# A change to a kernel

A Trainium2 kernel in raw Bass. Each change is traced through the code before it is run; then its result is given, and at the end why.

## The inputs

From the reference program:

~~~python
kernel_name = 'mk_sandwich_d2_jaxref_r4_fe0d1c'
~~~

The reference program's inputs, by name, type and shape:

~~~text
L0_attn_X: float32 [8, 512, 256]
L0_attn_Wq: float32 [512, 256]
L0_attn_Wk: float32 [512, 256]
L0_attn_Wv: float32 [512, 256]
L0_attn_Wo: float32 [256, 512]
L0_attn_lq1: float32 [16, 16]
L0_attn_lk1: float32 [16, 16]
L0_attn_lq2: float32 [16, 16]
L0_attn_lk2: float32 [16, 16]
L0_attn_rms_scale: float32 [32]
L0_ffn_wqkv: float32 [2, 256, 1536]
L0_ffn_q_scale: float32 [2, 64]
L0_ffn_k_scale: float32 [2, 64]
L0_ffn_wo: float32 [2, 512, 256]
L0_ffn_ln_g: float32 [2, 256]
L0_ffn_ln_b: float32 [2, 256]
L0_ffn_w1: float32 [2, 256, 1364]
L0_ffn_b1: float32 [2, 1364]
L0_ffn_w2: float32 [2, 682, 256]
L0_ffn_b2: float32 [2, 256]
L1_attn_Wqk_t: float32 [256, 256]
L1_attn_Wv_t: float32 [256, 256]
L1_attn_Wo_t: float32 [256, 256]
L1_attn_tau_t: float32 [16, 1, 1]
L1_attn_Wqk_c: float32 [256, 256]
L1_attn_Wv_c: float32 [256, 256]
L1_attn_Wo_c: float32 [256, 256]
L1_attn_tau_c: float32 [8, 1, 1]
L1_attn_ln1_w: float32 [256]
L1_attn_ln1_b: float32 [256]
L1_attn_ln2_w: float32 [256]
L1_attn_ln2_b: float32 [256]
L1_attn_gamma1: float32 [256]
L1_attn_gamma2: float32 [256]
L1_ffn_gate_w: float32 [256, 8]
L1_ffn_w1: float32 [8, 256, 512]
L1_ffn_b1: float32 [8, 512]
L1_ffn_ln1_g: float32 [8, 512]
L1_ffn_ln1_b: float32 [8, 512]
L1_ffn_w2: float32 [8, 512, 256]
L1_ffn_b2: float32 [8, 256]
L1_ffn_ln_g: float32 [256]
L1_ffn_ln_b: float32 [256]
~~~

## The kernel

This version passes the check below. Parts that the changes do not touch are left out, as marked.

~~~python
import concourse.bass as bass
from concourse import mybir
from contextlib import ExitStack
fp32 = mybir.dt.float32
fp32r = mybir.dt.float32r
bf16 = mybir.dt.bfloat16
ALU = mybir.AluOpType
ACT = mybir.ActivationFunctionType
AX = mybir.AxisListType
B, N, D = 8, 512, 256
P = 128
NT = N // P
KD = D // P
EPS = 1e-5
class Stage:
    def __init__(self, nc, name, side):
# ... lines 17 to 23 stand in the diff
        return Signal(self.ctx, self.nc, self.name + name, per_batch)
    def close(self):
        self.ctx.close()
        self.nc.clear_and_free_semaphores(self.ctx.semaphores)
        self.nc.all_engine_barrier()
class Signal:
    def __init__(self, ctx, nc, name, per_batch):
        self.sem = nc.alloc_semaphore(name=name)
        ctx.semaphores.append(self.sem)
        self.per_batch = per_batch
    def at(self, b, k):
        b, ahead = b if isinstance(b, tuple) else (b, 0)
        return b * self.per_batch + (ahead * self.per_batch + k)
def standing_wait(eng, sem, value, passed):
    eng.wait_ge(sem, value)
    eng.sem_inc(passed, 1)
class Order:
    def __init__(self, eng, steps, b):
        self.eng, self.steps, self.b, self.n = eng, steps, b, 0
    def __call__(self, ins, standing=None):
        self.n += 1
        ins.then_inc(self.steps.sem, 1)
        self.eng.wait_ge(self.steps.sem, self.steps.at(self.b, self.n))
        if standing is not None:
            self.eng.sem_inc(standing, 1)
    def close(self):
        assert self.n == self.steps.per_batch, f"{self.n} links in a batch"
def row_stats(nc, link, srcs, stats, mv, passed):
    for t, src in enumerate(srcs):
        last = nc.vector.bn_stats(stats[:, t, :], src)
    link(last, standing=passed)
    for t in range(len(srcs)):
        last = nc.vector.bn_aggr(mv[:, t, :], stats[:, t, :])
    return last
class InverseRoots:
    def __init__(self, ctx, nc, name, per_batch):
# ... lines 60 to 64 left out
        self.ready = Signal(ctx, nc, name + "_ready", per_batch)
    def step(self, pool, b, k, out, src, eps, neg_half):
# ... lines 67 to 69 left out
        self.nc.gpsimd.tensor_tensor(out, out, neg_half, ALU.pow).then_inc(self.ready.sem, 1)
    def wait(self, eng, b, k):
        eng.wait_ge(self.ready.sem, self.ready.at(b, k + 1))
# ... lines 73 to 76 left out
def differential_attention(nc, side, ident, x_dram, out_dram, normed_dram, wq, wk, wv, wo, lam_vecs, rms_scale, con):
    H, DH, M = 16, 16, 2
    D2 = M * DH * H
    HV = M * DH
# ... lines 81 to 83 left out
    HG = H // G
    TILES = J * 2 * M
    K_ALL = 4 * DH
    SLOTS = 8
# ... lines 88 to 112 left out
    sb, signal, ctx = own.sb, own.flag, own.ctx
    def run(following):
# ... lines 115 to 120 left out
        packed_qk = sb("packed_qk", [P, 2, SLOTS, M, N], fp32r)
# ... lines 122 to 129 left out
        wq_sb, wk_sb = sb("wq", [P, KD, M, H, DH]), sb("wk", [P, KD, M, H, DH])
# ... lines 131 to 180 left out
        y_psum, y_copied, y_ready = signal("y_psum", NT), signal("y_copied", NT), signal("y_ready")
        half_made, filled = signal("half_made"), signal("filled")
# ... lines 183 to 185 left out
        roots_in = InverseRoots(ctx, nc, "a_roots_in", 1)
# ... lines 187 to 192 left out
        def batches(eng, before, body, drain):
# ... lines 194 to 210 left out
        def _(sp):
# ... lines 212 to 219 left out
            def pack(b, hd):
                slot, j, r = hd % SLOTS, hd // HJ, DH * (hd % HJ)
                for n, pair in enumerate((slice(0, 3, 2), slice(0, 4, 3), slice(1, 3, 1), slice(1, 4, 2))):
                    sp.dma_start(packed_qk[DH * n:DH * (n + 1), :, slot, :, :].bitcast(fp32),
                                 halves[r:r + DH, pair, j, :, :].bitcast(fp32)).then_inc(packed[slot].sem, 16)
            def pack_next(b, heads):
                for hd in heads:
# ... lines 227 to 235 left out
            def store(b):
                sp.wait_ge(y_ready.sem, y_ready.at(b, 1))
# ... lines 238 to 261 left out
            def drain(b):
                sp.wait_ge(normed_stored.sem, normed_stored.at(b, 0))
                following.ahead_sync(sp)
# ... lines 265 to 269 left out
        def _(pool):
# ... lines 271 to 279 left out
            def norm_in(b):
                roots_in.step(pool, b, 0, rstd[:, :], mv[:, :, 1], EPS, neg_half[:, :, 0])
            def norm_input(b, tiles):
                if 0 in tiles:
                    standing_wait(pool, roots_in.ready.sem, roots_in.ready.at(b, 1), passed_pool.sem)
# ... lines 285 to 289 left out
            def norm_sum(b):
                standing_wait(pool, roots_sum.ready.sem, roots_sum.ready.at(b, 1), passed_pool.sem)
# ... lines 292 to 295 left out
            def add_residual(b):
                standing_wait(pool, res_loaded.sem, res_loaded.at(b, 16), passed_pool.sem)
                standing_wait(pool, y_normed.sem, y_normed.at(b, 1), passed_pool.sem)
                nc.gpsimd.tensor_tensor(x_res[:, :, :], x_res[:, :, :], y[:, :, :], ALU.add).then_inc(y_ready.sem, 1)
# ... lines 300 to 324 left out
            def before():
                norm_in(0)
                pool.wait_ge(roots_in.ready.sem, 1)
                nc.gpsimd.memset(packed_qk[K_ALL:K_ALL + 32, 0, :, :, :].bitcast(fp32), 0.0)
                nc.gpsimd.memset(packed_qk[K_ALL:K_ALL + 32, 1, :, :, :].bitcast(fp32), 1.0).then_inc(filled.sem, 1)
                pool.wait_ge(filled.sem, 1)
                nc.gpsimd.memset(v[:, :, :, :], 0.0).then_inc(filled.sem, 1)
                pool.wait_ge(filled.sem, 2)
                nc.gpsimd.memset(v[:, :, :, HV:HV + 1], 1.0).then_inc(filled.sem, 1)
                pool.wait_ge(filled.sem, 3)
                nc.gpsimd.memset(mask[:, 0:(NT - 1) * P], 0.0).then_inc(filled.sem, 1)
                pool.wait_ge(filled.sem, 4)
            batches(pool, before, body, lambda b: body(b, (-1,)))
        @block.tensor
        def _(pe):
# ... lines 340 to 395 left out
            def scores(b, hd, k):
# ... lines 397 to 400 left out
                for n, m in enumerate(maps):
                    last = nc.tensor.matmul(out[:, n * keys:(n + 1) * keys],
                                            packed_qk[0:K_ALL + 1, 0, slot, m, i * P:(i + 1) * P],
                                            packed_qk[0:K_ALL + 1, 1, slot, m, 0:keys], start=True, stop=True)
                last.then_inc(scores_ready.sem, 1)
            def scores_again(b, hd, k, live):
# ... lines 407 to 415 left out
                for c, m, at in UNITS_T[k]:
                    cols = N - c * P
                    last = nc.tensor.matmul(ps_again[u % 3][:, at:at + cols],
                                            packed_qk[0:K_ALL + 3, 1, slot, m, c * P:(c + 1) * P],
                                            packed_qk[0:K_ALL + 3, 0, slot, m, c * P:N], start=True, stop=True)
# ... lines 421 to 475 left out
            def before():
# ... lines 477 to 480 left out
                pe.wait_ge(filled.sem, 4)
# ... lines 482 to 487 left out
        def _(act):
# ... lines 489 to 520 left out
            def exp(b, hd, k, live):
# ... lines 522 to 527 left out
                nc.scalar.activation(probs_of(hd, k), ps_again[u % 3][:, :], ACT.Exp, scale=DH ** -0.5)\
# ... lines 529 to 543 left out
            def pack_maximum(b, p):
                act.wait_ge(max_low.sem, max_low.at(b, p + 1))
                slot = 2 * p % SLOTS
                for half in range(2):
                    row = K_ALL + 1 + half
                    act.dma_start(packed_qk[row:row + 1, 0, slot:slot + 2, :, :].bitcast(fp32),
# ... lines 550 to 574 left out
            def before():
# ... lines 576 to 579 left out
                act.wait_ge(filled.sem, 4)
# ... lines 581 to 585 left out
        def _(dve):
            def input_stats(b, t):
# ... lines 588 to 590 left out
                if t == NT - 1:
                    last.then_inc(x_linked.sem, 1)
                    standing_wait(dve, x_linked.sem, x_linked.at(b, 1), roots_in.passed_dve.sem)
                    for t in range(NT):
                        last = nc.vector.bn_aggr(mv[:, t, :], stats[:, t, :])
                    last.then_inc(roots_in.given.sem, 1)
# ... lines 597 to 653 left out
            def sum_stats(b, t):
                if t == 0:
                    dve.wait_ge(y_ready.sem, y_ready.at(b, 1))
# ... lines 657 to 707 left out
            def set_up():
# ... lines 709 to 715 left out
                nc.vector.tensor_reduce(lam_s[:, :, :], lam_pr.rearrange("p n (h d) -> p n h d", d=DH),
                                        AX.X, ALU.add).then_inc(setup_order.sem, 1)
                nc.vector.tensor_scalar(rms_col[:, :], rms_col[:, :], (1 - LAMBDA_INIT) * (2 * DH) ** 0.5, None,
# ... lines 719 to 726 left out
            def before():
                for t in range(NT):
                    input_stats(0, t)
                roots_in.wait(dve, 0, 0)
# ... lines 731 to 737 left out
                dve.wait_ge(filled.sem, 4)
# ... lines 739 to 745 left out
def window_attention(nc, side, ident, x_dram, out_dram, layer, w, con):
    H, DH = 8, 64
    INNER = H * DH
# ... lines 749 to 770 left out
    sb, signal, ctx = own.sb, own.flag, own.ctx
# ... lines 772 to 777 left out
    scale, crossed_scale = sb("scale", [P, 2, DH]), sb("crossed_scale", [P, 2, DH])
# ... lines 779 to 787 left out
    def ahead_sync(sp):
        sp.dma_start(x_in[:, :, :], x_v[0]).then_inc(x_loaded.sem, 16)
        for dst, src in first:
            sp.dma_start(dst, src).then_inc(first_in.sem, 16)
    def run(following):
# ... lines 793 to 806 left out
        cos, sin = sb("cos", [P, 2, NT, DH]), sb("sin", [P, 2, NT, DH])
# ... lines 808 to 816 left out
        tables_in, weights_in, made, made_pool = signal("tables_in"), signal("weights_in"), signal("made"), signal("made_pool")
# ... lines 818 to 830 left out
        y_psum, y_ready = signal("y_psum", 2), signal("y_ready", 2)
# ... lines 832 to 836 left out
        def batches(eng, before, body, drain):
            before()
            body(0, (0, 1))
            with eng.Fori(1, B - 1) as b:
# ... lines 841 to 845 left out
        def _(sp):
# ... lines 847 to 851 left out
            def load_next(b, following):
                standing_wait(sp, hT_psum.sem, hT_psum.at(b, KD), passed.sem)
                sp.dma_start(x_in[:, :, :], x_v[following]).then_inc(x_loaded.sem, 16)
# ... lines 855 to 859 left out
            def store(after):
                b = after - 1
                standing_wait(sp, y_ready.sem, y_ready.at(after, 0), passed.sem)
# ... lines 863 to 880 left out
            following.ahead_sync(sp)
            standing_wait(sp, y_ready.sem, y_ready.at(B, 0), passed.sem)
            sp.dma_start(out_v[B - 1], following.handed[:, :, :]).then_inc(following.arrived.sem, 16)
        @block.gpsimd
        def _(pool):
            nc.gpsimd.memset(hT[:, 1, 0:1], 0.0)
            nc.gpsimd.memset(neg_half[:, :], -0.5).then_inc(made_pool.sem, 1)
            pool.wait_ge(made_pool.sem, 1)
            def normalise_heads(b, n):
# ... lines 890 to 895 left out
                heads = rope[:, n, :].rearrange("p (h d) -> p h d", d=DH)
                nc.gpsimd.tensor_tensor(heads, heads, inv_norm[:, n, :].unsqueeze(2).to_broadcast([P, H, DH]),
# ... lines 898 to 918 left out
            following.ahead_gpsimd(pool)
        @block.tensor
        def _(pe):
            def bank_free(b, kind, n, live):
# ... lines 923 to 938 left out
                elif last == "y":
                    pe.wait_ge(y_ready.sem, y_ready.at(b, k + 1))
# ... lines 941 to 982 left out
            def scores(b, s, live):
# ... lines 984 to 995 left out
                for i in range(2):
                    t = 2 * half + i
                    keys = slice(max(t - 1, 0) * P, (t + 1) * P)
                    for r in range(2):
                        rows = slice(DH * r, DH * (r + 1))
# ... lines 1001 to 1015 left out
            def weigh(b, j, prior):
# ... lines 1017 to 1023 left out
                for c in (0, 2, 1, 3):
                    cols = min(W, N - c * P)
                    for r in range(2):
                        hd = 2 * j + r
                        last = nc.tensor.matmul(ps_o[DH * r:DH * (r + 1), c * P:c * P + cols],
                                                v[:, c, hd * DH:(hd + 1) * DH], probsT[:, r, c * W:c * W + cols],
# ... lines 1030 to 1070 left out
        def _(act):
            act.wait_ge(made_pool.sem, 1)
# ... lines 1073 to 1156 left out
        def _(dve):
            dve.wait_ge(first_in.sem, 16 * len(first))
            dve.wait_ge(tables_in.sem, 16 * len(tables))
            for c in range(2):
                for table, factor in ((cos, scale), (sin, crossed_scale)):
                    last = nc.vector.tensor_tensor(table[:, c, :, :], table[:, c, :, :],
                                                   factor[:, c, :].unsqueeze(1).to_broadcast([P, NT, DH]), ALU.mult)
            last.then_inc(made.sem, 1)
            dve.wait_ge(made.sem, 1)
            def rotate(b, n, first):
                t, c = n // 2, n % 2
                ps = bank("q", n)
                src = ps[:, :].rearrange("p (h s d) -> p h s d", s=2, d=DH // 2)
                straight = rope[:, n, :].rearrange("p (h d) -> p h d", d=DH)
                across = crossed[:, n % 2, :].rearrange("p (h s d) -> p h s d", s=2, d=DH // 2)
# ... lines 1172 to 1174 left out
                nc.vector.tensor_tensor(straight, ps[:, :].rearrange("p (h d) -> p h d", d=DH),
                                        cos[:, c, t, :].unsqueeze(1).to_broadcast([P, H, DH]), ALU.mult)
                for half in range(2):
                    last = nc.vector.tensor_tensor(
                        across[:, :, half, :], src[:, :, 1 - half, :],
                        sin[:, c, t, 32 * half:32 * half + 32].unsqueeze(1).to_broadcast([P, H, DH // 2]), ALU.mult)
                last.then_inc(qk_read.sem, 1)
                nc.vector.tensor_reduce(ss[:, n, :], sq[:, n % 2, :].rearrange("p (h d) -> p h d", d=DH), AX.X,
# ... lines 1183 to 1190 left out
            def add_residual(after, half):
# ... lines 1192 to 1196 left out
                out = following.handed if isinstance(after, int) and after == B else out_sb
                nc.vector.tensor_tensor(out[:, 2 * half:2 * half + 2, :], x_res[:, 2 * half:2 * half + 2, :],
                                        bank("y", half)[:, :].rearrange("p (t d) -> p t d", d=D), ALU.add)\
                  .then_inc(y_ready.sem, 1)
# ... lines 1201 to 1234 left out
            def drain(b):
                step(b, 0, (-1,))
                following.ahead_vector(dve)
# ... lines 1238 to 1241 left out
    own.ahead_sync, own.run = ahead_sync, run
    return own
def gated_ffn(nc, side, ident, y_dram, x_dram, out_dram, layer, w, con, cleared=None):
    HID = 682
# ... lines 1246 to 1249 left out
    LAST = layer == 1
    own = Stage(nc, f"f{layer}_", side)
    sb, signal, ctx = own.sb, own.flag, own.ctx
# ... lines 1253 to 1268 left out
    weights_in, made_pool = signal("weights_in"), signal("made_pool")
    loaded, stored = signal("loaded", 3 * 16), signal("stored", 16)
    y_res_in, x_res_in = signal("y_res_in", 16), signal("x_res_in", 16)
    hn_ready, y_taken, y_ready = signal("hn_ready"), signal("y_taken"), signal("y_ready")
# ... lines 1273 to 1276 left out
    roots_in, in_order = InverseRoots(ctx, nc, f"f{layer}_roots_in", 1), signal("in_order")
# ... lines 1278 to 1285 left out
    part = lambda c: min(P, HID - c * P)
    loads = []
    for lo, n, at in ((0, 0, 0), (HID, 1, G_AT)):
# ... lines 1289 to 1305 left out
    def ahead_sync(sp):
        load(sp, 0)
        with nc.allow_non_contiguous_dma(reason="a few small vectors, once"):
            for dst, src in loads:
                sp.dma_start(dst, src).then_inc(weights_in.sem, 16)
        sp.dma_start(y_res[:, :, :], y_v[0]).then_inc(y_res_in.sem, 16)
        if LAST:
            sp.dma_start(x_res[:, :, :], x_v[0]).then_inc(x_res_in.sem, 16)
    def ahead_gpsimd(pool):
# ... lines 1315 to 1318 left out
        nc.gpsimd.memset(neg_half[:, :], -0.5).then_inc(made_pool.sem, 1)
        pool.wait_ge(made_pool.sem, 1)
        roots_in.step(pool, 0, 0, rstd[:, :], mv[:, :, 1], EPS, neg_half[:, :])
    def take_stats(dve, b):
        dve.wait_ge(loaded.sem, loaded.at(b, 3 * 16))
        row_stats(nc, Order(dve, in_order, b), [shifted[:, t, :] for t in range(NT)], stats, mv,
                  roots_in.passed_dve.sem).then_inc(roots_in.given.sem, 1)
    def norm_input(dve, b):
        roots_in.wait(dve, b, 0)
        for t in range(NT):
            last = normalise(nc, hn[:, t, :], shifted[:, t, :], mv, rstd, t)
        last.then_inc(hn_ready.sem, 1)
    def ahead_vector(dve):
        dve.wait_ge(made_pool.sem, 1)
        take_stats(dve, 0)
        norm_input(dve, 0)
    def run(following):
        ps_a = [ctx.enter_context(nc.psum_tensor(f"f{layer}_ps_a{i}", [P, N], fp32)) for i in range(2)]
        ps_g = [ctx.enter_context(nc.psum_tensor(f"f{layer}_ps_g{i}", [P, N], fp32)) for i in range(2)]
        ps_t = [ctx.enter_context(nc.psum_tensor(f"f{layer}_ps_t{i}", [P, N], fp32)) for i in range(2)]
        ps_y = ctx.enter_context(nc.psum_tensor(f"f{layer}_ps_y", [P, NT, D], fp32))
        block = ctx.enter_context(nc.Block())
        @block.sync
        def _(sp):
            def store(b):
                sp.wait_ge(y_ready.sem, y_ready.at(b, 1))
                if b == B - 1:
                    sp.dma_start(out_v[b], following.handed[:, :, :]).then_inc(following.arrived.sem, 16)
                    return
                sp.dma_start(out_v[b], out_sb[:, :, :]).then_inc(stored.sem, 16)
                sp.wait_ge(stored.sem, stored.at(b, 16))
            if cleared is not None:
                lists = cleared[0:B * B * N, :].rearrange("(b p r u) d -> b p r (u d)", b=B, p=P, u=8)
            def clear(b):
                if cleared is not None:
                    sp.dma_start(lists[b], zeros[:, :].unsqueeze(1).to_broadcast([P, B * N // P // 8, 8 * (D + 2)]))\
                      .then_inc(zeros_out.sem, 16)
            for b in range(B):
                if b == 1:
                    sp.wait_ge(arrived.sem, 16)
                if b + 1 < B:
# ... lines 1360 to 1365 stand in the diff
                if b + 1 < B:
                    sp.wait_ge(y_taken.sem, y_taken.at(b, 1))
                    if not LAST:
                        store(b)
# ... lines 1370 to 1376 stand in the diff
        @block.gpsimd
        def _(pool):
            def norm_output(b):
                roots.step(pool, b, 0, rstd_y[:, :], mv_y[:, :, 1], EPS, neg_half[:, :])
                pool.wait_ge(roots.ready.sem, roots.ready.at(b, 1))
                out = following.handed if b == B - 1 else out_sb
                if b >= 1:
                    pool.wait_ge(stored.sem, stored.at(b - 1, 16))
                for t in range(NT):
                    last = nc.gpsimd.tensor_scalar(out[:, t, :], yn[:, t, :], mv_y[:, t, 0:1], rstd_y[:, t:t + 1],
                                                   ALU.subtract, ALU.mult)
                last.then_inc(normed.sem, 1)
                pool.wait_ge(normed.sem, normed.at(b, 1))
                pool.wait_ge(x_res_in.sem, x_res_in.at(b, 16))
                nc.gpsimd.tensor_tensor(out[:, :, :], out[:, :, :], x_res[:, :, :], ALU.add).then_inc(y_ready.sem, 1)
            for b in range(B):
                if LAST and b >= 1:
# ... lines 1394 to 1404 stand in the diff
            if LAST:
                norm_output(B - 1)
        @block.tensor
        def _(pe):
            pe.wait_ge(weights_in.sem, 16 * len(loads))
            def turn_input(b):
                pe.wait_ge(hn_ready.sem, hn_ready.at(b, 1))
                for k in range(KD):
                    for t in range(NT):
                        last = nc.tensor.transpose(ps_t[k][:, t * P:(t + 1) * P], hn[:, t, k * P:(k + 1) * P],
                                                   ident[:, :])
                    last.then_inc(hT_psum.sem, 1)
            def hidden(b, c):
                if c >= 2:
                    pe.wait_ge(gated_ready.sem, gated_ready.at(b, c - 1))
                elif b >= 1:
                    pe.wait_ge(gated_ready.sem, gated_ready.at(b - 1, CK - 1 + c))
                if c == CK - 1:
                    for k in range(KD):
                        last = nc.tensor.matmul(ps_a[c % 2][0:G_AT + REST, :], w1_rest[:, k, :], hT[:, k, :],
                                                start=k == 0, stop=k == KD - 1)
                    last.then_inc(a_psum.sem, 1)
                    return
                for ps, lo, done in ((ps_g, HID, g_psum), (ps_a, 0, a_psum)):
                    for k in range(KD):
                        last = nc.tensor.matmul(ps[c % 2][:, :], w1[:, k, lo + c * P:lo + (c + 1) * P], hT[:, k, :],
                                                start=k == 0, stop=k == KD - 1)
                    last.then_inc(done.sem, 1)
            turn_input(0)
            for b in range(B):
                pe.wait_ge(hT_ready.sem, hT_ready.at(b, KD))
                for c in range(CK):
                    hidden(b, c)
                if b + 1 < B:
                    turn_input(b + 1)
                if b >= 1:
                    pe.wait_ge(y_taken.sem, y_taken.at(b - 1, 1))
                for c in range(CK):
                    m = part(c)
# ... lines 1444 to 1478 left out
        def _(dve):
# ... lines 1480 to 1482 left out
                          roots.passed_dve.sem).then_inc(roots.given.sem, 1)
            def multiply(b, c):
                m = part(c)
                dve.wait_ge(gelu_ready.sem, gelu_ready.at(b, c + 1))
                dve.wait_ge(a_psum.sem, a_psum.at(b, c + 1))
                if b >= 1:
                    dve.wait_ge(y_psum.sem, y_psum.at(b - 1, 1))
                nc.vector.scalar_tensor_tensor(gated[0:m, c, :], ps_a[c % 2][0:m, :], b1[0:m, 0, c:c + 1],
                                               gelu[0:m, c % 2, :], ALU.add, ALU.mult).then_inc(gated_ready.sem, 1)
            def add_output(b):
                dve.wait_ge(y_psum.sem, y_psum.at(b, 1))
                dve.wait_ge(biased.sem, biased.at(b, 1))
                if LAST:
                    if b >= 1:
                        dve.wait_ge(normed.sem, normed.at(b - 1, 1))
                    nc.vector.tensor_tensor(yn[:, :, :], y_res[:, :, :], ps_y[:, :, :], ALU.add).then_inc(y_taken.sem, 1)
                    dve.wait_ge(y_taken.sem, y_taken.at(b, 1))
                else:
                    if b >= 1:
                        dve.wait_ge(stored.sem, stored.at(b - 1, 16))
                    out = following.handed if b == B - 1 else out_sb
                    nc.vector.tensor_tensor(out[:, :, :], y_res[:, :, :], ps_y[:, :, :], ALU.add).then_inc(y_ready.sem, 1)
                    dve.wait_ge(y_ready.sem, y_ready.at(b, 1))
                    dve.sem_inc(y_taken.sem, 1)
            for b in range(B):
                for c in range(CK):
                    multiply(b, c)
                    if c == 0 and LAST and b >= 1:
                        output_stats(b - 1)
                    if c == 1 and b + 1 < B:
                        take_stats(dve, b + 1)
                    if c == 3 and b + 1 < B:
                        norm_input(dve, b + 1)
                    if c == 4:
                        dve.wait_ge(y_res_in.sem, y_res_in.at(b, 16))
# ... lines 1518 to 1524 stand in the diff
                output_stats(B - 1)
        own.close()
    own.ahead_sync, own.ahead_vector, own.ahead_gpsimd, own.run = ahead_sync, ahead_vector, ahead_gpsimd, run
    return own
def diffusion_attention(nc, side, ident, x_dram, out_dram, w, con):
    H, DH = 16, 16
    CH, CDH = 8, 32
    ROWS = 32
    HG = P // ROWS
    G = H // HG
    GS = HG * NT
    STEPS = H * NT
    CHUNKS = STEPS // HG
    LAG = 22
    K_ALL = 4 * DH + 4
    C = float(DH) ** -0.5
    CC = float(N) ** -0.5
    EXTRA = {0: [("m", 3, -1)], 2: [("q", 2, 0)], 7: [("q", 3, 0)], 10: [("t", 2, -1)], 12: [("n", 1, 0)],
             13: [("o", 0, -1)], 16: [("m", 0, 0)], 26: [("v", 1, 0), ("t", 3, -1)], 27: [("o", 1, -1)],
             28: [("h", 0, 1)], 29: [("y", 0, -1)], 30: [("y", 1, -1)], 31: [("h", 1, 1)], 32: [("m", 1, 0)],
             33: [("q", 0, 1)], 37: [("g", 0, -1)], 38: [("g", 1, -1)], 39: [("q", 1, 1)], 40: [("c", 0, -1)],
             42: [("c", 1, -1), ("t", 0, 0)], 44: [("r", 0, -1)], 45: [("w", 0, -1)], 46: [("d", 0, -1)],
             47: [("w", 1, -1)], 48: [("m", 2, 0)], 50: [("n", 0, 1)], 51: [("x", 0, -1)], 53: [("z", 0, -1)],
             54: [("z", 1, -1)], 58: [("t", 1, 0)], 60: [("v", 0, 1)]}
    AFTER_EXP = {1: [("m", 3, -1)], 3: [("q", 2, 0)], 4: [("k", 2, 0)], 8: [("s", 2, -1), ("q", 3, 0)],
                 9: [("k", 3, 0)], 13: [("n", 1, 0)], 14: [("o", 0, -1)], 17: [("m", 0, 0)], 24: [("s", 3, -1)],
                 27: [("v", 1, 0)], 28: [("o", 1, -1)], 29: [("h", 0, 1)], 32: [("h", 1, 1)], 33: [("m", 1, 0)],
                 34: [("q", 0, 1)], 35: [("k", 0, 1)], 38: [("g", 0, -1)], 39: [("g", 1, -1)], 40: [("s", 0, 0)],
                 41: [("c", 0, -1), ("q", 1, 1)], 42: [("k", 1, 1)], 43: [("c", 1, -1)], 46: [("w", 0, -1)],
                 48: [("w", 1, -1), ("e", 0, -1)], 49: [("m", 2, 0)], 51: [("n", 0, 1)], 52: [("x", 0, -1)],
                 56: [("s", 1, 0)], 61: [("v", 0, 1)]}
    BEFORE_MAX = {2: [("m", 3, -1)], 11: [("t", 2, -1)], 18: [("m", 0, 0)], 27: [("t", 3, -1)], 30: [("y", 0, -1)],
                  31: [("y", 1, -1)], 34: [("m", 1, 0)], 43: [("t", 0, 0)], 45: [("r", 0, -1)], 47: [("l", 0, -1)],
                  50: [("m", 2, 0), ("f", 0, -1)], 54: [("z", 0, -1)], 55: [("z", 1, -1)], 59: [("t", 1, 0)]}
    AFTER_MAX = {5: [("q", 2, 0)], 10: [("q", 3, 0)], 14: [("n", 1, 0)], 15: [("i", 0, 1)], 16: [("i", 1, 1)],
                 17: [("i", 2, 1)], 18: [("i", 3, 1)], 31: [("a", 0, -1)], 32: [("a", 1, -1)], 34: [("g", 0, -1)],
                 36: [("q", 0, 1)], 43: [("q", 1, 1)], 52: [("n", 0, 1)], 55: [("b", 0, -1)], 56: [("b", 1, -1)]}
    RING = 4
    RING_USES, HELD_USES = [], []
    for s in range(STEPS):
        RING_USES.append(("s", s, 0))
        for use in EXTRA.get(s, ()):
            (HELD_USES if use[0] in "qnr" else RING_USES).append(use)
    RING_USES += [("free", 0, 0)] * (-len(RING_USES) % RING)
    AT = {use[:2]: n for uses in (RING_USES, HELD_USES) for n, use in enumerate(uses)}
    def ref(b, d):
        if isinstance(b, int):
            return b + d
        return (b[0], b[1] + d) if isinstance(b, tuple) else (b, d)
    own = Stage(nc, "c_", side)
    sb, signal, ctx = own.sb, own.flag, own.ctx
    x_v = x_dram.rearrange("b (t p) d -> b p t d", p=P)
    out_v = out_dram.rearrange("b (t p) d -> b p t d", p=P)
    handed, arrived = sb("handed", [P, NT, D]), signal("arrived", 16)
    own.handed, own.arrived = handed, arrived
    x_in, hn = sb("x_in", [P, NT, D]), sb("hn", [P, NT, D])
    packed_qk, v = sb("packed_qk", [P, 2, H, N], fp32r), sb("v", [P, NT, H, ROWS])
    wqk_in, wqk = sb("wqk_in", [P, KD, H, DH]), sb("wqk", [P, KD, H, 2, DH])
    ln = sb("ln", [P, 4, KD])
    q_scale = sb("q_scale", [P, G])
    tau_n, n_sign, n_take = sb("tau_n", [16, 2]), sb("n_sign", [16, 2]), sb("n_take", [16, 2])
    rows, ones = sb("rows", [P, 4]), sb("ones", [P, P])
    neg_norm, neg_half = sb("neg_norm", [P, 2, 16]), sb("neg_half", [P, NT])
    stats_in, mv_in, rstd_in = sb("stats_in", [P, NT, 6]), sb("mv_in", [P, NT, 2]), sb("rstd_in", [P, NT])
    var_in, rstd_both = sb("var_in", [P, NT]), sb("rstd_both", [P, NT])
    wv, wo = sb("wv", [P, KD, D]), sb("wo", [P, KD, D])
    wqc, wvc, woc = sb("wqc", [P, KD, D]), sb("wvc", [P, KD, D]), sb("woc", [P, KD, D])
    gamma = sb("gamma", [P, 2, D])
    tau_c = sb("tau_c", [P, KD])
    block_mask = sb("block_mask", [P, P])
    first_in, rest_in, made, made_pool = signal("first_in"), signal("rest_in"), signal("made"), signal("made_pool")
# ... lines 1596 to 1601 stand in the diff
    for n, name in enumerate(("ln1_w", "ln1_b", "ln2_w", "ln2_b")):
        first.append((ln[:, n, :], column(w[name])))
    per_group = w["tau_t"].rearrange("(j r) a c -> r (j a c)", r=HG)
    for r in range(HG):
        first.append((q_scale[ROWS * r:ROWS * r + ROWS, :], per_group[r].partition_broadcast(ROWS)))
    per_half = w["tau_t"].rearrange("(f j r) a c -> j r (f a c)", j=2, r=HG)
    for j in range(2):
        for half in range(2):
            at = 8 * j + HG * half
            first.append((tau_n[at:at + HG, :], per_half[j]))
    first.append((rows[:, :], con["rows"]))
    first.append((neg_norm[:, :, :], con["neg_norm"]))
    rest = []
    for dst, src in ((wv, w["Wv_t"]), (wo, w["Wo_t"]), (wqc, w["Wqk_c"]), (wvc, w["Wv_c"]), (woc, w["Wo_c"])):
        rest.append((dst[:, :, :], src.rearrange("(k p) n -> p k n", p=P)))
    for n in (1, 2):
        rest.append((gamma[:, n - 1, :], w[f"gamma{n}"].partition_broadcast(P)))
    per_group = w["tau_c"].rearrange("(j r) a c -> r (j a c)", r=HG)
    for r in range(HG):
        rest.append((tau_c[CDH * r:CDH * r + CDH, :], per_group[r].partition_broadcast(CDH)))
    rest.append((block_mask[:, :], con["block_mask"]))
    def ahead_sync(sp):
        sp.dma_start(x_in[:, :, :], x_v[0]).then_inc(x_loaded.sem, 16)
        with nc.allow_non_contiguous_dma(reason="a few small vectors, once"):
            for dst, src in first:
                sp.dma_start(dst, src).then_inc(first_in.sem, 16)
            for dst, src in rest:
                sp.dma_start(dst, src).then_inc(rest_in.sem, 16)
    def norm_in(pool, b):
        var = mv_in[:, :, 1]
        roots_in.step(pool, b, 0, rstd_in[:, :], var, EPS, neg_half[:, :])
        standing_wait(pool, roots_in.ready.sem, roots_in.ready.at(b, 1), passed_pool.sem)
        nc.gpsimd.tensor_tensor(var_in[:, :], var, rstd_in[:, :], ALU.mult).then_inc(in_order.sem, 1)
        pool.wait_ge(in_order.sem, in_order.at(b, 1))
        nc.gpsimd.tensor_tensor(var_in[:, :], var_in[:, :], rstd_in[:, :], ALU.mult).then_inc(in_order.sem, 1)
        standing_wait(pool, in_order.sem, in_order.at(b, 2), passed_pool.sem)
        nc.gpsimd.tensor_scalar(var_in[:, :], var_in[:, :], EPS, None, ALU.add).then_inc(in_order.sem, 1)
        pool.wait_ge(in_order.sem, in_order.at(b, 3))
        nc.gpsimd.tensor_tensor(var_in[:, :], var_in[:, :], neg_half[:, :], ALU.pow).then_inc(in_order.sem, 1)
        pool.wait_ge(in_order.sem, in_order.at(b, 4))
        nc.gpsimd.tensor_tensor(rstd_both[:, :], var_in[:, :], rstd_in[:, :], ALU.mult).then_inc(in_order.sem, 1)
    def norm_input(pool, b, prior):
        standing_wait(pool, in_order.sem, in_order.at(b, 5), passed_pool.sem)
        if prior:
            standing_wait(pool, hT_psum.sem, hT_psum.at(ref(b, -1), KD), passed_pool.sem)
        for t in range(NT):
# ... lines 1648 to 1660 stand in the diff
        norm_in(pool, 0)
        norm_input(pool, 0, False)
    def input_stats(dve, b, t, prior):
        if t == 0:
            dve.wait_ge(x_loaded.sem, x_loaded.at(b, 16))
        last = nc.vector.bn_stats(stats_in[:, t, :], x_in[:, t, :])
        if t == NT - 1:
            last.then_inc(stats_linked.sem, 1)
            standing_wait(dve, stats_linked.sem, stats_linked.at(b, 1), passed_dve.sem)
            if prior:
                standing_wait(dve, kept.sem, kept.at(ref(b, -1), 1), passed_dve.sem)
            for t in range(NT):
                last = nc.vector.bn_aggr(mv_in[:, t, :], stats_in[:, t, :])
            last.then_inc(roots_in.given.sem, 1)
    def ahead_vector(dve):
        dve.wait_ge(made_pool.sem, 3)
        for t in range(NT):
            input_stats(dve, 0, t, False)
        dve.wait_ge(first_in.sem, 16 * len(first))
        nc.vector.tensor_scalar(q_scale[:, :], q_scale[:, :], 2.0 * C, None, ALU.mult)
        nc.vector.tensor_scalar(n_sign[:, :], tau_n[:, :], rows[0:16, 2:3], C, ALU.mult, ALU.mult)
        nc.vector.tensor_scalar(n_take[:, :], tau_n[:, :], rows[0:16, 3:4], C, ALU.mult, ALU.mult).then_inc(made.sem, 1)
        nc.vector.tensor_copy(wqk[:, :, :, :, :].rearrange("p k h m d -> p (k h) m d"),
                              wqk_in[:, :, :, :].rearrange("p k h d -> p (k h) d").unsqueeze(2)
                              .to_broadcast([P, KD * H, 2, DH])).then_inc(made.sem, 1)
        dve.wait_ge(made.sem, 2)
    def run(following):
        x_res = sb("x_res", [P, NT, D])
        h, y = sb("h", [P, NT, D]), handed
        hn2 = sb("hn2", [P, NT, D])
        hT, hT2 = sb("hT", [P, KD, N]), sb("hT2", [P, KD, N])
        qsq = sb("qsq", [P, 2, N])
        halves = sb("halves", [P, 3, 2, N], fp32r)
        keys_half = sb("keys_half", [P, N], fp32r)
        norms_half, norms = sb("norms_half", [16, N], fp32r), sb("norms", [16, N], fp32r)
# ... lines 1696 to 1735 left out
        z_psum, z_added, y_normed, y_ready = signal("z_psum", 2), signal("z_added", 2), signal("y_normed"), signal("y_ready")
        passed = signal("passed", 0)
        roots = InverseRoots(ctx, nc, "c_roots", 2)
        def batches(eng, before, body, drain):
            before()
            body(0, (0, 1))
            with eng.Fori(1, B - 1) as b:
# ... lines 1743 to 1749 left out
        def _(sp):
            def pack(b, j, prior):
# ... lines 1752 to 1754 left out
                for r in range(HG):
                    hd, at = HG * j + r, ROWS * r
                    for n, pair in enumerate((slice(0, 3, 2), slice(1, 3, 1))):
                        sp.dma_start(packed_qk[ROWS * n:ROWS * (n + 1), :, hd, :].bitcast(fp32),
                                     halves[at:at + ROWS, pair, j % 2, :].bitcast(fp32)).then_inc(packed[hd].sem, 16)
            def pack_norms(b, j):
                sp.wait_ge(n_split.sem, n_split.at(b, j // 2 + 1))
                at = 8 * (j % 2)
                for side in range(2):
                    row = 2 * ROWS + 2 * side
                    sp.dma_start(packed_qk[row:row + 2, side, HG * j:HG * (j + 1), :].bitcast(fp32),
                                 norms[at:at + 8, :].bitcast(fp32)).then_inc(n_packed[j].sem, 16)
            def store(b):
                standing_wait(sp, y_ready.sem, y_ready.at(b, 1), passed.sem)
# ... lines 1769 to 1772 left out
            def load_next(b, following):
                standing_wait(sp, hn_ready.sem, hn_ready.at(b, 1), passed.sem)
                sp.dma_start(x_in[:, :, :], x_v[following]).then_inc(x_loaded.sem, 16)
# ... lines 1776 to 1789 left out
            sp.wait_ge(made_pool.sem, 1)
# ... lines 1791 to 1800 left out
            following.ahead_sync(sp)
        @block.gpsimd
        def _(pool):
# ... lines 1804 to 1816 left out
            def root_between(b):
                roots.step(pool, b, 0, rstd[:, :], mv[:, :, 1], EPS, neg_half[:, :])
                standing_wait(pool, roots.ready.sem, roots.ready.at(b, 1), passed_pool.sem)
            def norm_output(b):
                roots.step(pool, b, 1, rstd[:, :], mv[:, :, 1], EPS, neg_half[:, :])
                standing_wait(pool, roots.ready.sem, roots.ready.at(b, 2), passed_pool.sem)
# ... lines 1823 to 1827 left out
                out = following.handed if isinstance(b, int) and b == B - 1 else x_res
                nc.gpsimd.tensor_tensor(out[:, :, :], x_res[:, :, :], y[:, :, :], ALU.add).then_inc(y_ready.sem, 1)
# ... lines 1830 to 1840 left out
            def drain(b):
                make_h(b - 1)
                root_between(b - 1)
                following.ahead_gpsimd(pool)
# ... lines 1845 to 1847 left out
        def _(pe):
# ... lines 1849 to 1894 left out
            def turn(b, k, kind, src, ready, done):
                if k == 0:
                    pe.wait_ge(ready.sem, ready.at(b, 1))
# ... lines 1898 to 1931 left out
            def scores(b, s):
# ... lines 1933 to 1937 left out
                nc.tensor.matmul(bank("s", s)[:, :], packed_qk[0:K_ALL, 0, hd, i * P:(i + 1) * P],
                                 packed_qk[0:K_ALL, 1, hd, :], start=True, stop=True).then_inc(scores_ready.sem, 1)
            def scores_again(b, u, prior):
# ... lines 1941 to 1948 left out
                nc.tensor.matmul(ps_again[u % 2][:, :], packed_qk[0:K_ALL + 2, 1, hd, c * P:(c + 1) * P],
                                 packed_qk[0:K_ALL + 2, 0, hd, :], start=True, stop=True).then_inc(scoresT_ready.sem, 1)
            def weigh(b, q, prior):
# ... lines 1952 to 1959 left out
                for r in range(HG):
                    last = nc.tensor.matmul(ps_o[ROWS * r:ROWS * (r + 1), :], v[:, c, HG * g + r, :], probsT[:, q % 2, r, :],
# ... lines 1962 to 2000 left out
            def subtract_norms(b, _):
                pe.wait_ge(gdiag_ready.sem, gdiag_ready.at(b, 1))
                nc.tensor.matmul(bank("d", 0)[:, 0:KD * P], ones[:, :], gdiag[:, :, :], start=True, stop=False)
                for c in range(KD):
                    last = nc.tensor.matmul(bank("d", 0)[:, c * P:(c + 1) * P], gdiag[:, c, :], ones[:, :], start=False,
# ... lines 2006 to 2052 left out
        def _(act):
            act.wait_ge(first_in.sem, 16 * len(first))
            act.wait_ge(made.sem, 2)
            act.wait_ge(made_pool.sem, 3)
# ... lines 2057 to 2083 left out
            def evacuate_v(b, f, prior):
# ... lines 2085 to 2087 left out
                heads = 2 * HG
                nc.scalar.copy(v[:, :, heads * f:heads * (f + 1), 0:DH],
                               bank("v", f)[:, :].rearrange("p (t h d) -> p t h d", t=NT, d=DH)).then_inc(v_ready.sem, 1)
# ... lines 2091 to 2110 left out
            def pack_maxima(b, g):
                act.wait_ge(max_split.sem, max_split.at(b, g + 1))
                act.dma_start(packed_qk[K_ALL:K_ALL + 2, 0, HG * g:HG * (g + 1), :].bitcast(fp32),
# ... lines 2114 to 2182 left out
        def _(dve):
# ... lines 2184 to 2232 left out
            def combine(b, g):
# ... lines 2234 to 2236 left out
                heads = bank("t", g)[:, :].rearrange("p (t r d) -> p t r d", t=NT, d=ROWS)
                nc.vector.reciprocal(inv[:, :, :], heads[:, :, :, DH]).then_inc(inverted.sem, 1)
                dve.wait_ge(inverted.sem, inverted.at(b, g + 1))
                nc.vector.tensor_tensor(o[:, :, g * HG * DH:(g + 1) * HG * DH].rearrange("p t (r d) -> p t r d", d=DH),
                                        heads[:, :, :, 0:DH], inv[:, :, :].unsqueeze(3).to_broadcast([P, NT, HG, DH]),
# ... lines 2242 to 2337 left out
            def drain(b):
                for s in range(STEPS):
                    step(b, s, (-1,))
                    if s == GS * G // 2 + GS // 4:
                        following.ahead_vector(dve)
            batches(dve, before, body, drain)
        own.close()
    own.ahead_sync, own.ahead_vector, own.ahead_gpsimd, own.run = ahead_sync, ahead_vector, ahead_gpsimd, run
    own.ahead_fill = ahead_fill
    return own
def expert_mixture(nc, side, ident, x_dram, out_dram, sorted_dram, mixed_dram, w, con):
    E, H = 8, 512
    KH = H // P
    TILES = B * NT
    ROWS = B * N
    BLOCKS = 2 * TILES + E - 1
    SPARE = E * ROWS
    HOLD = 4
    own = Stage(nc, "d_", side)
    sb, signal, ctx = own.sb, own.flag, own.ctx
# ... lines 2358 to 2364 left out
    ones, before_me = sb("ones", [P, P]), sb("before_me", [P, P])
# ... lines 2366 to 2370 left out
    gates_in, made_pool = signal("gates_in"), signal("made_pool")
    x_loaded, x_linked, h_ready = signal("x_loaded", 16), signal("x_linked"), signal("h_ready")
    roots_in = InverseRoots(ctx, nc, "d_roots_in", 1)
    gates = [(gate_w[:, :, :], w["gate_w"].rearrange("(k p) e -> p k e", p=P)),
             (ones[:, :], con["all_ones"]), (before_me[:, :], con["before_me"]), (iota[:, :], con["iota"]),
             (regions[:, :], con["regions"]), (block_starts[:, :], con["block_starts"]),
             (numbers[:, :], con["block_numbers"]), (goals[:, :], con["goals"]), (up_to[:, :, :], con["up_to"])]
    def ahead_sync(sp):
        sp.dma_start(x[0][:, :, :], x_v[0]).then_inc(x_loaded.sem, 16)
        for dst, src in gates:
            sp.dma_start(dst, src).then_inc(gates_in.sem, 16)
    def ahead_gpsimd(pool):
        nc.gpsimd.memset(counts[:, 0, :], 0.0)
        nc.gpsimd.memset(neg_half[:, :], -0.5).then_inc(made_pool.sem, 1)
        pool.wait_ge(made_pool.sem, 1)
        roots_in.step(pool, 0, 0, rstd_in[:, :], mv_in[:, :, 1], EPS, neg_half[:, :])
    def input_stats(dve, b):
# ... lines 2388 to 2395 left out
        last.then_inc(roots_in.given.sem, 1)
    def norm_input(dve, b):
        roots_in.wait(dve, b, 0)
# ... lines 2399 to 2401 left out
    def ahead_vector(dve):
        dve.wait_ge(made_pool.sem, 1)
        input_stats(dve, 0)
        norm_input(dve, 0)
    def run(following):
# ... lines 2407 to 2458 left out
        y_psum, y_ready = signal("y_psum"), signal("y_ready")
# ... lines 2460 to 2522 left out
        def _(pool):
# ... lines 2524 to 2542 left out
            def send(j):
                pool.wait_ge(y_ready.sem, y_ready.at(j, 1))
# ... lines 2545 to 2551 left out
            for s in range(B + 2):
                if 0 < s < B:
                    roots_in.step(pool, s, 0, rstd_in[:, :], mv_in[:, :, 1], EPS, neg_half[:, :])
# ... lines 2555 to 2567 left out
            def root_of_output(b):
# ... lines 2569 to 2573 left out
                pool.wait_ge(roots_out.ready.sem, roots_out.ready.at(b, 1))
# ... lines 2575 to 2587 left out
        def _(pe):
# ... lines 2589 to 2607 left out
            def rank(b):
# ... lines 2609 to 2613 left out
                nc.tensor.matmul(ps_h[b % 2][:, 0:NT * E], ones[:, :],
# ... lines 2615 to 2622 left out
            nc.tensor.matmul(ps_t[0][:, 0:E], ones[:, :], counts[:, TILES, :], start=True, stop=True)\
# ... lines 2624 to 2653 left out
            def output(j):
                pe.wait_ge(g_ready.sem, g_ready.at(j, 1))
                if j >= 2:
                    pe.wait_ge(y_ready.sem, y_ready.at(j - 2, 1))
# ... lines 2658 to 2671 left out
            def sum_results(b):
                if b >= 4:
                    pe.wait_ge(scaled_once.sem, scaled_once.at(b - 4, 1))
                elif b == 3:
                    pe.wait_ge(y_ready.sem, y_ready.at(BLOCKS, 0))
# ... lines 2677 to 2751 left out
        def _(dve):
# ... lines 2753 to 2838 left out
            link(nc.vector.scalar_tensor_tensor(row_f[:, :], expert_f[0:1, :], float(ROWS), row_f[:, :], ALU.mult, ALU.add))
# ... lines 2840 to 2860 left out
            def take_output(j):
# ... lines 2862 to 2865 left out
                nc.vector.tensor_tensor(y[:, j % HOLD, :], ps_y[j % 2][:, 0:D], b2[:, bass.ds(e * D, D)], ALU.add)\
                  .then_inc(y_ready.sem, 1)
# ... lines 2868 to 2874 left out
            def sum_stats(b):
                dve.wait_ge(sum_psum.sem, sum_psum.at(b, 1))
                if b >= 1:
                    dve.wait_ge(roots_sum.ready.sem, roots_sum.ready.at(b - 1, 1))
# ... lines 2879 to 2916 left out
    own.ahead_sync, own.ahead_vector, own.ahead_gpsimd, own.run = ahead_sync, ahead_vector, ahead_gpsimd, run
    return own
def build(nc, a, con, out):
# ... lines 2920 to 2924 left out
    rows = nc.dram_tensor("rows_dram", (8 * B * N + P, D + 2), fp32).ap()
    mixed = nc.dram_tensor("mixed_dram", (4 * P + 2 * B * N, D), fp32).ap()
    lam_vecs = [first[n] for n in ("lq1", "lk1", "lq2", "lk2")]
    with ExitStack() as ctx:
# ... lines 2929 to 2938 left out
        following = stages[0]("left")
        for n in range(len(stages)):
            now, following = following, stages[n + 1](("right", "left")[n % 2]) if n + 1 < len(stages) else None
            now.run(following)
def mask_constants(np, bf):
# ... lines 2944 to 2951 left out
    same = head[:, None] == head[None, :]
# ... lines 2953 to 2956 left out
    before, own = np.where(k < q, low, 0.0), np.where(k > q, low, 0.0)
# ... lines 2958 to 2967 left out
    both = lambda x: np.concatenate([x, x], 1)
# ... lines 2969 to 2973 left out
    con["all_ones"] = np.ones((128, 128), np.float32)
    con["before_me"] = np.triu(np.ones((128, 128), np.float32), 1)
# ... lines 2976 to 2979 left out
    con["up_to"] = np.tile(np.tril(np.ones((8, 8), np.float32))[None], (128, 1, 1))
# ... lines 2981 to 3009 left out
~~~

## The check

Each version is built for the chip and then run in the instruction-level simulator with its race detector on. The run must end, and the outputs must be finite and agree with the reference within bounds. A version can fail by a data race, a semaphore race, a deadlock, NaN or inf, wrong values, a read of memory that it has not written, or a refusal by the build. The simulator fills memory that was never written with NaN and refuses most reads of bytes that still belong to an earlier tile. The race detector takes semaphore waits and drains, with what follows from them, as order. Queue order serves between TensorE's matmuls and transposes, except in the row-tile case below; on another engine it does not order a compute instruction's write after an earlier compute instruction's read, whatever the distance. It also counts as data races, when nothing orders them, two engines on one PSUM bank and 32-partition quadrant, reads included; two matmuls from different row tiles of one tiling mode into one bank and quadrant; and two Pool instructions in which different Q7 cores both read or both write the same 16 partitions, the cores being counted from each operand's start partition. A wait on an engine's compute instruction covers its earlier compute instructions. Most reads of SBUF or PSUM bytes last written under another tensor's name are refused, padding included.

## Change 1, to the kernel above

~~~diff
--- before.py
+++ after.py
@@ -17,7 +17,7 @@
         self.nc, self.name, self.side = nc, name, side
         self.ctx = ExitStack()
         self.ctx.semaphores = []
-        self.ahead_sync = self.ahead_vector = self.ahead_gpsimd = self.ahead_fill = lambda eng: None
+        self.ahead_sync = self.ahead_vector = self.ahead_gpsimd = self.ahead_fill = lambda eng, part=0: None
     def sb(self, name, shape, dt=fp32):
         return self.ctx.enter_context(self.nc.sbuf_tensor(self.name + name, shape, dt, side=self.side))
     def flag(self, name, per_batch=1):
@@ -1360,6 +1360,8 @@
                     sp.wait_ge(hn_ready.sem, hn_ready.at(b, 1))
                     load(sp, b + 1)
                 clear(b)
+                if b == B - 3:
+                    following.ahead_sync(sp)
                 if LAST and b >= 1:
                     store(b - 1)
                     sp.dma_start(x_res[:, :, :], x_v[b]).then_inc(x_res_in.sem, 16)
@@ -1370,7 +1372,6 @@
                     sp.dma_start(y_res[:, :, :], y_v[b + 1]).then_inc(y_res_in.sem, 16)
             if cleared is not None:
                 sp.dma_start(cleared[B * B * N:, :], zeros[:, 0:D + 2]).then_inc(zeros_out.sem, 16)
-            following.ahead_sync(sp)
             store(B - 1)
             if cleared is not None:
                 sp.wait_ge(zeros_out.sem, 16 * (B + 1))
@@ -1394,11 +1395,11 @@
                     norm_output(b - 1)
                 if b + 1 < B:
                     roots_in.step(pool, b + 1, 0, rstd[:, :], mv[:, :, 1], EPS, neg_half[:, :])
-                if b + 3 == B:
-                    if LAST:
+                if b < B - 2:
+                    if LAST and b >= 1:
                         pool.wait_ge(y_ready.sem, y_ready.at(b - 1, 1))
                     pool.wait_ge(roots_in.ready.sem, roots_in.ready.at(b + 1, 1))
-                    following.ahead_fill(pool)
+                    following.ahead_fill(pool, b)
             if LAST:
                 pool.wait_ge(y_ready.sem, y_ready.at(B - 2, 1))
             following.ahead_gpsimd(pool)
@@ -1518,7 +1519,7 @@
                         nc.vector.tensor_tensor(y_res[:, :, :], y_res[:, :, :],
                                                 b2[:, :].unsqueeze(1).to_broadcast([P, NT, D]), ALU.add)\
                           .then_inc(biased.sem, 1)
-                    if c == 2 and b + 1 == B:
+                    if c == 2 and b + 2 == B:
                         following.ahead_vector(dve)
                 add_output(b)
             if LAST:
@@ -1596,6 +1597,7 @@
     x_loaded, stats_linked, in_order = signal("x_loaded", 16), signal("stats_linked"), signal("in_order", 5)
     hn_ready, kept, hT_psum = signal("hn_ready"), signal("kept"), signal("hT_psum", KD)
     passed_pool, passed_dve = signal("passed_pool", 0), signal("passed_dve", 0)
+    filled = signal("filled")
     roots_in = InverseRoots(ctx, nc, "c_roots_in", 1)
     first = []
     first.append((wqk_in[:, :, :, :], w["Wqk_t"].rearrange("(k p) (h d) -> p k h d", p=P, d=DH)))
@@ -1648,13 +1650,19 @@
             last = nc.gpsimd.tensor_scalar(hn[:, t, :], x_in[:, t, :], mv_in[:, t, 0:1], rstd_both[:, t:t + 1],
                                            ALU.subtract, ALU.mult)
         last.then_inc(hn_ready.sem, 1)
-    def ahead_fill(pool):
-        nc.gpsimd.memset(packed_qk[2 * ROWS:3 * ROWS, :, :, :].bitcast(fp32), 1.0).then_inc(made_pool.sem, 1)
-        pool.wait_ge(made_pool.sem, 1)
-        nc.gpsimd.memset(ones[:, :], 1.0)
-        nc.gpsimd.memset(v[:, :, :, :], 0.0).then_inc(made_pool.sem, 1)
-        pool.wait_ge(made_pool.sem, 2)
-        nc.gpsimd.memset(v[:, :, :, DH:DH + 1], 1.0)
+    FILLS = 6
+    def ahead_fill(pool, part):
+        heads = range(part * H // FILLS, (part + 1) * H // FILLS)
+        for hd in heads:
+            nc.gpsimd.memset(packed_qk[2 * ROWS:3 * ROWS, :, hd, :].bitcast(fp32), 1.0).then_inc(filled.sem, 1)
+        pool.wait_ge(filled.sem, (part + 1) * H // FILLS)
+        if part < FILLS - 1:
+            return
+        nc.gpsimd.memset(ones[:, :], 1.0).then_inc(made_pool.sem, 1)
+        for t in range(NT):
+            nc.gpsimd.memset(v[:, t, :, :], 0.0).then_inc(filled.sem, 1)
+        pool.wait_ge(filled.sem, H + NT)
+        nc.gpsimd.memset(v[:, :, :, DH:DH + 1], 1.0).then_inc(made_pool.sem, 1)
         nc.gpsimd.memset(neg_half[:, :], -0.5).then_inc(made_pool.sem, 1)
         pool.wait_ge(made_pool.sem, 3)
     def ahead_gpsimd(pool):
~~~

### Trace

1. Hunks in order.
 - 17: the default ahead hooks accept `part=0`.
 - 1360 and 1370: in the feed-forward stage `following.ahead_sync(sp)` moves from after the SP loop into trip b = B-3 = 5, after `clear(b)` and before `store(b-1)`.
 - 1394: `ahead_fill` runs on Pool in trips 0..5 with `part = b`, after waits on `y_ready` (LAST, b >= 1) and `roots_in.ready`.
 - 1518: `ahead_vector(dve)` moves from trip 7 to trip 6 at c == 2.
 - 1596: new semaphore `filled` in the diffusion stage.
 - 1648: `ahead_fill` is split into 6 parts over `packed_qk`, `ones`, `v`, `neg_half`, counting on `filled` and `made_pool`.

2. Hook signatures. `following.ahead_fill(pool, b)` meets either the default lambda or `def ahead_fill(pool, part)`. Window attention sets only `ahead_sync` and `run`, so it takes the lambda. The printed calls all match.

3. Head ranges. `part * H // FILLS` with H = 16 and FILLS = 6 gives 0, 2, 5, 8, 10, 13, 16. The parts cover heads 0-1, 2-4, 5-7, 8-9, 10-12 and 13-15. The trips are `if b < B - 2`, that is b = 0..5, so every part runs once. The waits on `filled` are 2, 5, 8, 10, 13, 16, each the total issued so far. The last part adds NT = 4 increments and waits for `H + NT` = 20. No wait asks for more than was issued, and none can be met while one of the counted memsets is unfinished.

4. `made_pool`. Increments now come from `ones`, the `v[:, :, :, DH:DH + 1]` column, and `neg_half`: three, as `pool.wait_ge(made_pool.sem, 3)` and DVE's and ACT's waits require. Does SP's `sp.wait_ge(made_pool.sem, 1)` still cover the ones in rows 64..95 of `packed_qk`? The `ones` memset is issued only after the Pool wait for `filled` at 16, so value 1 follows all sixteen head fills. The second increment follows the wait for 20, which covers `ones` too, so value 1 has one possible source. The last two increments have no wait between them, but the printed later waits ask for 3, the full total. An unprinted wait on value 2 cannot be judged.

5. Pool cores. The Trainium skill's GPSIMD page says consecutive Pool instructions are not a barrier between the Q7 cores. The head fills start at partition 64, the others at 0, so different cores could touch partitions 64..95. Within a part all fills start at 64. Before a part stands `pool.wait_ge(roots_in.ready.sem, roots_in.ready.at(b + 1, 1))`, whose producer is the newest Pool instruction (`roots_in.step` comes after `norm_output`), so it covers the earlier ones. After a part stands the wait on `filled`. In part 5 that wait separates the start-64 fills from `ones`. `ones`, `v` and `neg_half` all start at 0 and so keep core and partitions matched. The zeroing of `v` and its overwritten column are separated by the wait for 20.

6. New Pool waits, possible deadlock? Trip 0 waits `roots_in.ready` = 2; its step needs DVE's `take_stats(dve, 1)` at b = 0, c = 1, which does not need the fill. `y_ready` is skipped at b = 0, where no `norm_output` has run; at b = 1 it asks for 1, just produced by `norm_output(0)`. Trip 5 asks for 5 from `norm_output(4)` and 7 roots in. The latter needs `take_stats(dve, 6)` at DVE trip 5, c = 1. All of these precede DVE trip 6.

7. DVE trip 6, c = 2: `dve.wait_ge(made_pool.sem, 3)` needs Pool trip 5. That needs `output_stats(4)` (DVE b = 5, c = 0), `stored` of batch 3 (SP trip 4), `x_res_in` of batch 4 (SP trip 4) and step 6's inputs: all earlier. Then `x_loaded` and `first_in` need SP trip 5. SP reaches it after `y_taken` of batch 4 (DVE trip 4) and `hn_ready` of batch 5 (DVE trip 4, c = 3); `clear(5)` only issues a DMA, and `ahead_sync` contains no wait. There is no cycle. At c = 3 `norm_input(dve, 7)` needs Pool trip 6, which needs `output_stats(5)` at c = 0 and `take_stats(dve, 7)` at c = 1, both already issued.

8. The earlier `ahead_sync` reads `x_v[0]` from DRAM. Is this stage's output of batch 0 landed, assuming it is the next stage's input? For LAST, `store(0)` runs in SP trip 1 and ends with `sp.wait_ge(stored.sem, stored.at(b, 16))`; by trip 5 stores 0..3 have landed. For the other layer stores 0..4 have. The Trainium skill's DMA page says the full increment means the data has landed, so the read is ordered on the same queue by that wait. The other sources are weights and constants. Destinations `x_in`, `wqk_in`, `ln` and so on belong to the following stage's own allocation, made before `run`, after the older stage's closing barrier. The new stage's `handed` is still written only for b = 7.

9. What DVE writes early: `stats_in`, `mv_in`, `q_scale`, `n_sign`, `n_take`, `wqk`. The printed other consumers, `norm_in` and `norm_input` on Pool, come in `ahead_gpsimd` after the loop and go through `roots_in.given`. `x_in` is not reloaded until the next stage's `load_next`, behind `hn_ready`. Moving the block adds no PSUM access.

10. Build side. Per-head memsets use `[64:96, :, hd, :]` with a bitcast, the form already used by the pack DMAs; `v[:, t, :, :]` is a plain SBUF operand. SBUF does not grow. One more semaphore is taken; the total in use cannot be formed from the printed lines. `filled` is in `ctx.semaphores` and is cleared at close.

11. Weighing. The riskiest new access is the fill of `packed_qk` partitions 64..95 beside Pool work that starts at partition 0; `pool.wait_ge(filled.sem, (part + 1) * H // FILLS)` after it and the `roots_in.ready` wait before it close that. The earlier DMA read of batch 0 is closed by the `stored` wait. No fault was found in the printed lines, so the version is expected to pass.

Verdict before the run: it passes the check (chance of passing: 87 in 100).

### Result

The version passed the check. It also gave the right result on a Trainium2 chip.

## Why change 1 passed

A near version failed with a data race:

~~~text
RaceCondition: Serialization hazard (Pool instruction with Q7 core 4 writing SBUF partitions 64-79 then Pool instruction with Q7 core 0 writing SBUF partitions 64-79): the earlier instruction is Pool instruction #1118 and engine Pool is only synchronized with Pool instructions through #1117 when the current instruction issues; two Q7 cores both reading, or both writing, the same 16 SBUF partitions at the same time can corrupt data and hang the Pool engine (seen on trn2 hardware). Make the Pool engine wait for the earlier instruction's completion before it issues the current one.
Earlier instruction:
[cut]
~~~

From that version to this one:

~~~diff
--- before.py
+++ after.py
@@ -1397,4 +1397,7 @@
                     roots_in.step(pool, b + 1, 0, rstd[:, :], mv[:, :, 1], EPS, neg_half[:, :])
                 if b < B - 2:
+                    if LAST and b >= 1:
+                        pool.wait_ge(y_ready.sem, y_ready.at(b - 1, 1))
+                    pool.wait_ge(roots_in.ready.sem, roots_in.ready.at(b + 1, 1))
                     following.ahead_fill(pool, b)
             if LAST:
@@ -1653,7 +1656,7 @@
         for hd in heads:
             nc.gpsimd.memset(packed_qk[2 * ROWS:3 * ROWS, :, hd, :].bitcast(fp32), 1.0).then_inc(filled.sem, 1)
+        pool.wait_ge(filled.sem, (part + 1) * H // FILLS)
         if part < FILLS - 1:
             return
-        pool.wait_ge(filled.sem, H)
         nc.gpsimd.memset(ones[:, :], 1.0).then_inc(made_pool.sem, 1)
         for t in range(NT):
~~~

The easiest place to break is the meeting of two kinds of Pool instruction on partitions 64-95. The per-head fills write `packed_qk[2 * ROWS:3 * ROWS, :, hd, :]`, whose operand starts at partition 64, so core 0 serves 64-79. The stage's other Pool work, such as `norm_output` and `roots_in.step`, uses operands of all partitions from 0, where core 4 serves 64-79. The change interleaves the two kinds in six trips instead of one.

Two waits keep them apart. Before each part, `pool.wait_ge(roots_in.ready.sem, roots_in.ready.at(b + 1, 1))` waits on the newest Pool instruction, and a wait on an engine's compute instruction covers its earlier compute instructions. After each part, `pool.wait_ge(filled.sem, (part + 1) * H // FILLS)` asks for every fill issued so far: 2, 5, 8, 10, 13, 16.

The near version lacked the waits before each part and waited on `filled` only in the last part. Its message names core 4 writing partitions 64-79, then core 0 writing them, with Pool synchronized one instruction short. That order is likely the final `pow` of `roots_in.step` followed by the first head fill, the side closed by the `roots_in.ready` wait. The rule comes from the message and the check's statement on Pool cores.

The trace in hindsight. The forecast was right. Step 5 decided it: it named the start-64 and start-0 operands, the wait on either side of a part, and why the `roots_in.ready` producer is the newest Pool instruction. Recounted: head bounds 0, 2, 5, 8, 10, 13, 16; `filled` ends at 20; `made_pool` gets three increments; the `roots_in.ready` waits run from 2 in trip 0 to 7 in trip 5. Step 4 left open an unprinted wait on `made_pool` at 2, and step 10 the semaphore total; the pass settles both for this build. Step 8 assumed that the stage's output is the next stage's input, and that the next stage is allocated before `run`; the loop `following = ... stages[n + 1]...` ahead of `now.run(following)` supports the latter.

To carry over. When Pool memsets that start at a nonzero partition are split and interleaved with Pool work starting at partition 0, check for a completion wait both before and after every piece, counting cores from each operand's start.
